# A change to a kernel

A Trainium2 kernel in raw Bass. Each change is traced through the code before it is run; then its result is given, and at the end why.

## The inputs

From the reference program:

~~~python
kernel_name = 'mk_recurrent_d1_jaxref_r8_3e0b0f'
~~~

The reference program's inputs, by name, type and shape:

~~~text
L0_attn_x: float32 [8, 512, 128]
L0_attn_Wq: float32 [128, 128]
L0_attn_Wk: float32 [128, 128]
L0_attn_Wv: float32 [128, 128]
L0_attn_Wo: float32 [128, 128]
L0_attn_compressibility: float32 [16, 1, 1]
L0_attn_phase_threshold: float32 [16, 1, 1]
L0_ffn_norm1_w: float32 [128]
L0_ffn_norm2_w: float32 [128]
L0_ffn_wq: float32 [128, 128]
L0_ffn_wk: float32 [128, 128]
L0_ffn_wv: float32 [128, 128]
L0_ffn_wo: float32 [128, 128]
L0_ffn_router_w: float32 [128, 8]
L0_ffn_sh_gate: float32 [128, 256]
L0_ffn_sh_up: float32 [128, 256]
L0_ffn_sh_down: float32 [256, 128]
L0_ffn_e_gate: float32 [8, 128, 256]
L0_ffn_e_up: float32 [8, 128, 256]
L0_ffn_e_down: float32 [8, 256, 128]
~~~

## The kernel

This version passes the check below. Parts that the changes do not touch are left out, as marked.

~~~python
import concourse.bass as bass
from concourse import mybir
from contextlib import ExitStack
B, L, D = 8, 512, 128
H, HD = 16, 8
E, F = 8, 256
NE = E + 1
NT = L // 128
NG = H // 4
VW = 12
NFH = F // 128
PAIRS = [(0, 0), (0, 1), (0, 2), (1, 0), (1, 1), (2, 0)]
HP = H // 2
HALF = 64
ROW_ADD = HD * len(PAIRS)
RUNS = {"X": (0, 4), "Y": (4, 6), "Z": (6, 8)}
MASKED = -10000.0
NEVER = -1e30
STAGE1 = [(g, "all", [j]) for g in range(NG) for j in range(NT)]
STAGE2 = [(g, kind, js) for g in range(NG) for kind, js in (("first", [0]), ("second", [1]), ("rest", [3, 2]))]
ATTENTION = STAGE1 + STAGE2
N1, UNITS = len(STAGE1), len(ATTENTION)
SLOTS = 4
def width(n):
    _g, kind, js = ATTENTION[n]
    return L if kind == "all" else sum(L - 128 * j for j in js)
MAX = {run: [("max", 2 * hp + r, t) for hp in range(*pairs) for t in range(NT) for r in range(2)] for run, pairs in RUNS.items()}
EXPERT, END = UNITS, UNITS + NE
PLACES = {n: [] for n in range(END + 1)}
def spread(work, counts):
    at = 0
    for n, count in counts.items():
        PLACES[n] += work[at:at + count]
        at += count
    assert at == len(work)
spread(MAX["Y"], {0: 1, 1: 4, 2: 4, 3: 4, 4: 3})
spread(MAX["Z"], {4: 1, 5: 3, 6: 4, 7: 4, 8: 4})
# ... lines 38 to 59 left out
AHEAD = {"xnT", "hT", "Q2", "K2", "V2", "Q1", "K1", "V1", "maxT_X", *MAX["X"]}
class Uses:
    def __init__(self, own, following, before=(0, 0)):
        self.places = {n: [w for w in work if (following if w in AHEAD else own)] for n, work in PLACES.items()}
        self.order = [w for n in sorted(self.places) for w in self.places[n]]
        self.at = {name: n for n, name in enumerate(self.order)}
        self.total = [(len(self.order) + 1) // 2, len(self.order) // 2]
        self.before = before
    def __call__(self, name):
        n = self.at[name]
        return n % 2, self.before[n % 2] + n // 2
    def row(self, it):
        later = Uses.__new__(Uses)
        later.places, later.order, later.at, later.total = self.places, self.order, self.at, self.total
        later.before = tuple(b + it * t for b, t in zip(self.before, self.total))
        return later
FIRST = Uses(False, True)
LOOP = Uses(True, True, FIRST.total)
LAST = Uses(True, False, LOOP.row(B - 1).before)
S_USES = UNITS + NE
O_USES = (2 * NG // 2 + 1, 2 * NG // 2)
WEIGHED = 2 * len(STAGE2)
DOWNS = NE + 1
DEPTH = 3
DVE_FIRST, DVE_ROW = 39, 55
SPLIT_STEPS = 8
def program(nc, x, par, n1w, n2w, w1, w2, router, w_gu, w_dn, out):
# ... lines 87 to 89 left out
    with ctx_:
        def sb(name, shape, t=fp32):
            return ctx_.enter_context(nc.sbuf_tensor(name, shape, t))
        def sem(name):
            return ctx_.enter_context(nc.semaphore(name))
        xin = sb("xin", [128, NT, D])
        xres = sb("xres", [128, NT, D])
        xn = sb("xn", [128, NT, D])
        ht = sb("ht", [128, NT, D])
        x1 = sb("x1", [128, NT, D])
        h2t = sb("h2t", [128, NT, D])
        ctxs = ht
        ctxT = sb("ctxT", [128, L])
        xnT = sb("xnT", [128, L])
        hT = sb("hT", [128, L])
        h2T = sb("h2T", [128, L])
        h2hi = sb("h2hi", [128, L], fp32r)
        h2lo = sb("h2lo", [128, L], fp32r)
        sT = sb("sT", [128, L])
        gT = h2T
        corr = h2T[:, :].rearrange("p (t d) -> p t d", t=NT)
        split = [sb(f"split{i}", [128, L]) for i in range(2)]
        parts = [sb(f"parts{i}", [128, 3, L], bf16) for i in range(2)]
        stack = {n: sb("stack" + n, [128, HP, L], bf16) for n in ("Q2", "K2", "Q1", "K1")}
        V2 = sb("V2", [128, NT, H, VW])
        V1 = sb("V1", [128, NT, H, VW])
        PT = sb("PT", [128, SLOTS, 4 * L])
        AB = [PT[:, i, 0:NFH * L] for i in range(DEPTH)]
        CB = sb("CB", [128, E, L])
        OS = sb("OS", [128, NG, L])
        cT = sb("cT", [E, L])
        wgu_hi = sb("wgu_hi", [128, NE, 2 * F], fp32r)
        wgu_lo = sb("wgu_lo", [128, NE, 2 * F], fp32r)
        wdn = sb("wdn", [128, NE, NFH, D])
        w1s = sb("w1s", [128, 4, D])
        w2s = sb("w2s", [128, 4, D])
        rts = sb("rts", [128, E])
        n1s = sb("n1s", [128, 1])
        n2s = sb("n2s", [128, 1])
        ident = sb("ident", [128, 128])
        identb = sb("identb", [128, 128], bf16)
        below = sb("below", [128, 128])
        never = sb("never", [128, 128], bf16)
        ones = sb("ones", [128, 128])
        nmax = sb("nmax", [128, 2, HP, NT])
        count = {run: 2 * (p1 - p0) * NT for run, (p0, p1) in RUNS.items()}
        mh = {run: sb("mh" + run, [128, 2, n], bf16) for run, n in count.items()}
        mT = {run: sb("mT" + run, [2 * n, 128], bf16) for run, n in count.items()}
        stats = sb("stats", [128, NT, 6])
        mv = sb("mv", [128, NT, 2])
        root = sb("root", [128, 3, NT])
        rinv = sb("rinv", [128, 3, NT])
        newton = sb("newton", [128, 2, NT])
        ssum = sb("ssum", [128, NT])
        rden = sb("rden", [128, NT, H])
        dsum = sb("dsum", [128, NT, H])
        dcorr = sb("dcorr", [128, NT, H])
        cneg = sb("cneg", [128, H])
        qs1 = sb("qs1", [128, 1])
        pars = sb("pars", [128, 2, H + 1])
        pt = [sb(f"pt{i}", [128, H + 1]) for i in range(8)]
        bparts = sb("bparts", [128, 3, H])
        bsplit = sb("bsplit", [128, 3, H], bf16)
        brow = sb("brow", [128, HP])
        iota_i = sb("iota_i", [128, E], dt.int32)
        rest_i = sb("rest_i", [128, NT], dt.int32)
        iota_f = sb("iota_f", [128, E])
        rest_f = sb("rest_f", [128, NT])
        lmax = sb("lmax", [128, NT])
        ld = sb("ld", [128, NT, E])
        lp = sb("lp", [128, NT, E])
        lq = sb("lq", [128, NT, E])
        lsum = sb("lsum", [128, NT])
        wgap = sb("wgap", [128, NT])
        top = sb("top", [128, NT, 8])
        topi = sb("topi", [128, NT, 8], dt.uint32)
        topf = sb("topf", [128, NT, 8])
        dtop = sb("dtop", [128, NT])
        wtop = sb("wtop", [128, 2, NT])
        comb = sb("comb", [128, NT, E])
        gu_raw = [PT[:, 2 * i:2 * i + 2, :].rearrange("p s n -> p (s n)")[:, 4096 - NE * F:4096]
                  .rearrange("p (e n) -> p e n", e=NE) for i in range(2)]
        scratch = {n: nc.dram_tensor("scr" + n, [3, 128, L], bf16).ap() for n in stack}
        weights_of = nc.dram_tensor("scrC", [E, L], fp32).ap()
        def pb(name, cols):
            return ctx_.enter_context(nc.psum_tensor(name, [128, cols], fp32))
        S = [pb("S0", 1024), pb("S1", 1024)]
        O = [pb("O0", 512), pb("O1", 512)]
        M = [pb("M0", 512), pb("M1", 512)]
        s_full, s_read = [sem("s_full0"), sem("s_full1")], [sem("s_read0"), sem("s_read1")]
        m_full, m_read = [sem("m_full0"), sem("m_full1")], [sem("m_read0"), sem("m_read1")]
        o_read = [sem("o_read0"), sem("o_read1")]
        pv_done = sem("pv_done")
        weighed = sem("weighed")
        cb_stored, cb_full = sem("cb_stored"), [sem(f"cb_full{e}") for e in range(E)]
        routed = sem("routed")
        routed_last = sem("routed_last")
        down_done = sem("down_done")
        xn_ready, h_ready, h2_ready, h2r_ready = (sem(n) for n in ("xn_ready", "h_ready", "h2_ready", "h2r_ready"))
        squared = sem("squared")
        exps_ready, gap_ready, top_ready, comb_ready = (sem(n) for n in ("exps_ready", "gap_ready", "top_ready", "comb_ready"))
        parts_ready, prod_ready = sem("parts_ready"), sem("prod_ready")
        max_ready = {run: sem("max_ready" + run) for run in RUNS}
        stored = {n: sem("stored" + n) for n in stack}
        stacked = {n: sem("stacked" + n) for n in stack}
        row_in = {run: sem("row_in" + run) for run in RUNS}
        xin_in, xres_in, written = sem("xin_in"), sem("xres_in"), sem("written")
        par_in, w_in, gu_in, dn_in = sem("par_in"), sem("w_in"), sem("gu_in"), sem("dn_in")
        n_in = sem("n_in")
        gu_hi, scaled = sem("gu_hi"), sem("scaled")
        dve_step, pool_step = sem("dve_step"), sem("pool_step")
        passed = sem("passed")
        carried = sem("carried")
        gated = sem("gated")
        cleared, shaped, counted, kset, setup, tau_step = (
            sem(n) for n in ("cleared", "shaped", "counted", "kset", "setup", "tau_step"))
        x_t = x.rearrange("b (t p) d -> b p t d", p=128)
        out_t = out.rearrange("b (t p) d -> b p t d", p=128)
        block = ctx_.enter_context(nc.Block())
        def full(u, name):
            k, n = u(name)
            return m_full[k], n + 1
        def read(u, name):
            k, n = u(name)
            return m_read[k], n + 2
        def free(u, name):
            k, n = u(name)
            return m_read[k], n + 1
        def wait_apart(engine, semaphore, value):
            engine.wait_ge(semaphore, value)
            engine.sem_inc(passed, 1)
        def score_use(it, n):
            return n % 2, it * S_USES + n // 2
        def acc_use(it, G):
            return G % 2, it * O_USES[G % 2] + G // 2
        @block.sync
        def _(sp):
            sp.dma_start(xin[:, :, :], x_t[0]).then_inc(xin_in, 16)
            sp.dma_start(pars[:, :, :], par).then_inc(par_in, 16)
            sp.dma_start(n1s[:, :], n1w).then_inc(n_in, 16)
            sp.dma_start(n2s[:, :], n2w).then_inc(n_in, 16)
            sp.dma_start(rts[:, :], router).then_inc(w_in, 16)
            def restack(names, first, bt):
                for i, name in enumerate(names):
                    sp.wait_ge(parts_ready, bt * 4 + first + i + 1)
                    sp.dma_start(scratch[name].rearrange("a p n -> p a n"), parts[(first + i) % 2][:, :, :]).then_inc(stored[name], 16)
                for name in names:
                    side = 0 if name[0] == "Q" else 1
                    sp.wait_ge(stored[name], bt * 16 + 16)
                    for r in range(2):
                        for c, pair in enumerate(PAIRS):
                            sp.dma_start(stack[name][HALF * r + HD * c:HALF * r + HD * c + HD, :, :],
                                         scratch[name][pair[side]].rearrange("(h r d) n -> r d h n", r=2, d=HD)[r])\
                                .then_inc(stacked[name], 16)
            def maxima_rows(run):
                per, (p0, p1) = count[run] // 2, RUNS[run]
                for part in range(2):
                    for r in range(2):
                        at, i = HALF * r + ROW_ADD + part, 2 * part + r
                        sp.dma_start(stack["Q2"][at:at + 1, p0:p1, :].rearrange("o h (t n) -> o (h t) n", n=128),
                                     mT[run][i * per:(i + 1) * per, :]).then_inc(row_in[run], 16)
            def prepare(u, bt, it=None):
                if it is None:
                    restack(("Q2", "K2"), 0, bt)
                    sp.wait_ge(setup, 2)
                    restack(("Q1", "K1"), 2, bt)
                else:
                    for k in range(2):
                        wait_apart(sp, s_full[k], it * S_USES + N1)
                    restack(("Q2",), 0, bt)
                    restack(("K2",), 1, bt)
                    for k in range(2):
                        wait_apart(sp, s_full[k], it * S_USES + UNITS)
                    spread_weights(u, it)
                    restack(("Q1",), 2, bt)
                    restack(("K1",), 3, bt)
                wait_apart(sp, *read(u, "maxT_X"))
                maxima_rows("X")
            def spread_weights(u, it):
                wait_apart(sp, *read(u, "combT"))
                sp.dma_start(weights_of, cT[:, :]).then_inc(cb_stored, 16)
                wait_apart(sp, cb_stored, it * 16 + 16)
                for e in range(E):
                    sp.dma_start(CB[:, e, :], weights_of[e:e + 1, :].broadcast_to([128, L])).then_inc(cb_full[e], 16)
            def row(u, it, following):
                if following:
                    wait_apart(sp, h_ready, it + 1)
                    sp.dma_start(xin[:, :, :], x_t[bass.ds(it + 1, 1)].rearrange("o p t d -> (o p) t d")).then_inc(xin_in, 16)
                sp.dma_start(xres[:, :, :], x_t[bass.ds(it, 1)].rearrange("o p t d -> (o p) t d")).then_inc(xres_in, 16)
                for run in ("Y", "Z"):
                    wait_apart(sp, *read(u, "maxT_" + run))
                    maxima_rows(run)
                if following:
                    prepare(u, it + 1, it)
                else:
                    spread_weights(u, it)
                wait_apart(sp, *read(u, "outT"))
                sp.dma_start(out_t[bass.ds(it, 1)].rearrange("o p t d -> (o p) t d"), xres[:, :, :]).then_inc(written, 16)
                wait_apart(sp, written, it * 16 + 16)
            sp.wait_ge(kset, 2)
            prepare(FIRST, 0)
            for it in range(B - 1):
                row(LOOP.row(it), it, True)
            row(LAST, B - 1, False)
        @block.gpsimd
        def _(pool):
            g = nc.gpsimd
            g.memset(ident[:, :], 0.0).then_inc(cleared, 1)
            g.memset(below[:, :], 1.0).then_inc(cleared, 1)
            g.memset(bparts[:, :, :], 1.0).then_inc(cleared, 1)
            g.memset(ones[:, :], 1.0).then_inc(shaped, 1)
# ... lines 301 to 303 left out
            g.affine_select(out=ident[:, :], in_=ident[:, :], compare_op=ALU.not_equal, fill=1.0, base=0,
                            pattern=[[-1, 128]], channel_multiplier=1).then_inc(shaped, 1)
            g.affine_select(out=below[:, :], in_=below[:, :], compare_op=ALU.is_gt, fill=0.0, base=0,
                            pattern=[[-1, 128]], channel_multiplier=1).then_inc(shaped, 1)
            bp = bparts[:, :, :].rearrange("p a (h r) -> p a h r", r=2)
            g.affine_select(out=bp, in_=bp, compare_op=ALU.is_equal, fill=0.0, base=-ROW_ADD,
                            pattern=[[-1, 3], [0, HP], [-HALF, 2]], channel_multiplier=1).then_inc(shaped, 1)
            g.memset(stack["K2"][:, :, :].bitcast(dt.uint32), 0x3F803F80).then_inc(kset, 1)
            g.memset(stack["Q2"][:, :, :].bitcast(dt.uint32), 0).then_inc(kset, 1)
            def split_steps(u, name, bt, following):
                i = ("Q2", "K2", "Q1", "K1").index(name)
                s, p, c = split[i % 2], parts[i % 2], bt * SPLIT_STEPS + 2 * i
                wait_apart(pool, *read(u, name))
                g.tensor_tensor(s[:, :], s[:, :], p[:, 0, :], ALU.subtract).then_inc(pool_step, 1)
                yield
                wait_apart(pool, pool_step, c + 1)
                g.tensor_tensor(p[:, 1, :], s[:, :], ones[:, 0:1].broadcast_to([128, L]), ALU.mult).then_inc(pool_step, 1)
                yield
                wait_apart(pool, pool_step, c + 2)
                g.tensor_tensor(p[:, 2, :], s[:, :], p[:, 1, :], ALU.subtract).then_inc(parts_ready, 1)
                yield
            def weigh_expert(it, e):
                k, c = score_use(it, 2 * (EXPERT + e) + 1)
                pool.wait_ge(s_read[k], c + 2)
                pool.wait_ge(cb_full[e - 1], it * 16 + 16)
                a = AB[e % DEPTH].rearrange("p (f n) -> p f n", f=NFH)
                w = CB[:, e - 1, :].unsqueeze(1).broadcast_to([128, NFH, L])
                g.tensor_tensor(a, a, w, ALU.mult).then_inc(routed, 1)
            def row(u, it, following):
                wait_apart(pool, xn_ready, it + 1)
                wait_apart(pool, down_done, it * DOWNS + DEPTH)
                g.tensor_scalar(x1[:, :, :], xn[:, :, :], 1.0, None, ALU.mult).then_inc(carried, 1)
                for n in range(N1, UNITS):
                    if following and n == 18:
                        steps = split_steps(u, "Q2", it + 1, True)
                    if following and n == 21:
                        steps = split_steps(u, "K2", it + 1, True)
                    if following and 18 <= n < 24:
                        next(steps)
                for e in range(1, NE - 1):
                    if following and e < 3:
                        for _step in split_steps(u, ("Q1", "K1")[e - 1], it + 1, True):
                            pass
                    weigh_expert(it, e)
            pool.wait_ge(kset, 2)
            for name in ("Q2", "K2", "Q1", "K1"):
                for _step in split_steps(FIRST, name, 0, False):
                    pass
            pool.wait_ge(gu_hi, 2)
# ... lines 353 to 355 left out
            for it in range(B - 1):
                row(LOOP.row(it), it, True)
            row(LAST, B - 1, False)
        @block.scalar
        def _(act):
# ... lines 361 to 363 left out
            def tau():
                act.wait_ge(par_in, 16)
                for raw, w in zip(gu_raw, (w_gu[:, :, 0, :], w_gu[:, :, 1, :])):
                    act.dma_start(raw, w).then_inc(gu_in, 16)
                act.dma_start(wdn[:, :, :, :], w_dn).then_inc(dn_in, 16)
                a.activation(pt[0][:, :], pars[:, 0, :], ACT.Abs).then_inc(tau_step, 1)
                act.wait_ge(tau_step, 1)
                a.activation(pt[1][:, :], pt[0][:, :], ACT.Exp, scale=-1.0).then_inc(tau_step, 1)
                act.wait_ge(tau_step, 3)
                a.activation(pt[3][:, :], pt[2][:, :], ACT.Ln).then_inc(tau_step, 1)
            def evacuate(u, name, dst, **scale):
                k, _n = u(name)
                act.wait_ge(*full(u, name))
                a.activation(dst, M[k][0:dst.shape[0], 0:dst.shape[-1]], ACT.Identity, **scale).then_inc(m_read[k], 1)
            def copy_v(u, name, V):
                k, _n = u(name)
                act.wait_ge(*full(u, name))
                a.activation(V[:, :, :, 0:HD], M[k][:, :].rearrange("p (t h d) -> p t h d", t=NT, h=H),
                             ACT.Copy).then_inc(m_read[k], 1)
            def projection(u, name, bt):
                i = ("Q2", "K2", "Q1", "K1").index(name)
                k, _n = u(name)
                scale = {"Q2": {"scale": HD ** -0.5}, "Q1": {"scale": qs1[:, :]}}.get(name, {})
                if i >= 2:
                    act.wait_ge(stored[("Q2", "K2")[i - 2]], bt * 16 + 16)
                elif not isinstance(bt, int) or bt > 0:
                    act.wait_ge(stored[("Q1", "K1")[i]], bt * 16)
                act.wait_ge(*full(u, name))
                a.activation(split[i % 2][:, :], M[k][:, :], ACT.Identity, **scale)
                a.activation(parts[i % 2][:, 0, :], M[k][:, :], ACT.Identity, **scale).then_inc(m_read[k], 1)
# ... lines 394 to 413 left out
            def acc_out(it, G):
                k, _c = acc_use(it, G)
                last = NT * G + NT - 1 if G < NG else N1 + 3 * (G - NG) + 2
                act.wait_ge(pv_done, it * UNITS + last + 1 + SLOTS)
                a.activation(OS[:, G % NG, :], O[k][:, :], ACT.Copy).then_inc(o_read[k], 1)
            def weights(it, n, q):
                w = width(n)
                if q == 0:
                    act.wait_ge(pv_done, it * UNITS + n + 1)
                if q == 0 and n in (0, 2):
                    act.wait_ge(down_done, it * DOWNS + n + 1)
                k, c = score_use(it, 2 * n + q)
                act.wait_ge(s_full[k], c + 1)
                a.activation(PT[:, n % SLOTS, 2 * q * w:2 * q * w + 2 * w].rearrange("p (r n) -> p r n", r=2),
                             S[k][:, :].rearrange("p (r n) -> p r n", r=2)[:, :, 0:w],
                             ACT.Exp if n < N1 else ACT.Sigmoid).then_inc(s_read[k], 1)
# ... lines 430 to 483 left out
            for it in range(B - 1):
                row(LOOP.row(it), it, True)
            row(LAST, B - 1, False)
        @block.vector
        def _(dve):
            v = nc.vector
            steps = [0, 0]
            def step(ins, apart=False):
                ins.then_inc(dve_step, 1)
                steps[0] += 1
                if apart:
                    wait_apart(dve, dve_step, steps[1] + steps[0])
                else:
                    dve.wait_ge(dve_step, steps[1] + steps[0])
            def norm_stats(bt):
                dve.wait_ge(xin_in, bt * 16 + 16)
                for t in range(NT):
                    last = v.bn_stats(stats[:, t, :], xin[:, t, :])
                step(last, apart=True)
                for t in range(NT):
                    last = v.bn_aggr(mv[:, t, :], stats[:, t, :])
                step(last)
                v.tensor_scalar(root[:, 0, :], mv[:, :, 1], 1e-5, None, ALU.add)
                step(v.tensor_scalar(root[:, 1, :], mv[:, :, 1], 1.0 + 1e-6, 1e-11, ALU.mult, ALU.add))
                inverse_root(rinv[:, 0:2, :], root[:, 0:2, :], newton[:, :, :])
            def inverse_root(y, x, t):
                step(v.tensor_scalar(y.bitcast(dt.int32), x.bitcast(dt.int32), 1, None, ALU.logical_shift_right))
                step(v.tensor_scalar(y.bitcast(dt.int32), y.bitcast(dt.int32), -1.0, 1597463007.0, ALU.mult, ALU.add))
                for _i in range(3):
                    step(v.tensor_tensor(t, y, x, ALU.mult))
                    step(v.scalar_tensor_tensor(t, t, -0.5, y, ALU.mult, ALU.mult))
                    step(v.scalar_tensor_tensor(y, t, 1.5, y, ALU.add, ALU.mult))
            def norm_apply(bt):
                for dst, i, ready in ((xn, 0, xn_ready), (ht, 1, h_ready)):
                    for t in range(NT):
                        last = v.tensor_scalar(dst[:, t, :], xin[:, t, :], mv[:, t, 0:1], rinv[:, i, t:t + 1],
                                               ALU.subtract, ALU.mult)
                    last.then_inc(ready, 1)
            def maximum(u, name):
                _m, h, t = name
                k, _n = u(name)
                dve.wait_ge(*full(u, name))
                v.tensor_reduce(nmax[:, h % 2, h // 2, t:t + 1], M[k][:, :], AX.X, ALU.max, negate=True).then_inc(m_read[k], 1)
            def maxima_parts(u, run):
                blocks, dst, ready = MAX[run], mh[run], max_ready[run]
                for b in blocks[-2:]:
                    dve.wait_ge(*read(u, b))
                p0, p1 = RUNS[run]
                src = nmax[:, :, p0:p1, :].rearrange("p r h t -> p r (h t)")
                hi, lo = (dst[:, part, :].rearrange("p (r n) -> p r n", r=2) for part in range(2))
                step(v.tensor_copy(hi, src))
                v.tensor_tensor(lo, src, hi, ALU.subtract).then_inc(ready, 1)
# ... lines 536 to 552 left out
            def weigh(it, n, q):
                k, c = score_use(it, 2 * n + q)
                dve.wait_ge(s_read[k], c + 2)
                w = width(n)
                p = PT[:, n % SLOTS, 2 * q * w:2 * q * w + 2 * w]
                v.scalar_tensor_tensor(p, p, 1.0, p, ALU.subtract, ALU.mult).then_inc(weighed, 1)
            def router(u, it):
# ... lines 560 to 563 left out
                step(v.reciprocal(lsum[:, :], lsum[:, :]))
                step(v.tensor_tensor(lp[:, :, :], lp[:, :, :], lsum[:, :].unsqueeze(2).broadcast_to([128, NT, E]), ALU.mult), apart=True)
                for t in range(NT):
                    last = v.max(top[:, t, :], lp[:, t, :])
# ... lines 568 to 573 left out
            def combine(it):
                dve.wait_ge(top_ready, it + 1)
                for i, half in ((0, 0.5), (1, -0.5)):
                    last = v.tensor_scalar(wtop[:, i, :], wgap[:, :], half, 0.5, ALU.mult, ALU.add)
                step(last)
                shape = [128, NT, E]
                for i, dst in ((0, lp), (1, lq)):
                    step(v.tensor_tensor(dst[:, :, :], iota_f[:, :].unsqueeze(1).broadcast_to(shape),
                                         topf[:, :, i:i + 1].broadcast_to(shape), ALU.is_equal))
                    step(v.tensor_tensor(dst[:, :, :], dst[:, :, :], wtop[:, i, :].unsqueeze(2).broadcast_to(shape), ALU.mult))
                v.tensor_tensor(comb[:, :, :], lp[:, :, :], lq[:, :, :], ALU.add).then_inc(comb_ready, 1)
# ... lines 585 to 614 left out
            def row(u, it, following):
# ... lines 616 to 628 left out
                for n in range(N1, UNITS):
# ... lines 630 to 633 left out
                    if n == 24:
# ... lines 635 to 637 left out
                        for t in range(NT):
                            last = v.tensor_scalar(h2t[:, t, :], x1[:, t, :], rinv[:, 2, t:t + 1], None, ALU.mult)
                        last.then_inc(h2_ready, 1)
                    if n == 26:
# ... lines 642 to 645 left out
                for e in range(NE):
# ... lines 647 to 659 left out
                    if e > 0:
                        for name in work[early:]:
                            take(u, it, name)
                    if following and EXPERT + e == last_x:
                        maxima_parts(u, "X")
                dve.wait_ge(s_read[1], it * S_USES + S_USES + 1)
# ... lines 666 to 675 left out
                v.tensor_tensor(xres[:, :, :].rearrange("p t d -> p (t d)"), M[k][:, :],
                                xres[:, :, :].rearrange("p t d -> p (t d)"), ALU.add).then_inc(m_read[k], 1)
                assert steps[0] <= DVE_ROW and (not following or steps[0] == DVE_ROW), steps
            for k in range(2):
                dve.sem_inc(m_read[k], 1)
                dve.sem_inc(s_read[k], 1)
            norm_stats(0)
            norm_apply(0)
            dve.wait_ge(tau_step, 2)
            v.tensor_scalar(pt[2][:, :], pt[1][:, :], 1.0, None, ALU.add).then_inc(tau_step, 1)
            v.memset(V2[:, :, :, :], 0.0)
            step(v.memset(V1[:, :, :, :], 0.0))
            v.memset(V2[:, :, :, HD:HD + 1], 1.0)
            v.memset(V1[:, :, :, HD:HD + 1], 1.0).then_inc(setup, 1)
            dve.wait_ge(tau_step, 4)
            step(v.tensor_scalar(pt[4][:, :], pt[2][:, :], -1.0, None, ALU.add))
            step(v.tensor_scalar(pt[5][:, :], pt[4][:, :], 0.0, None, ALU.is_equal))
            step(v.tensor_tensor(pt[6][:, :], pt[4][:, :], pt[5][:, :], ALU.add))
            step(v.reciprocal(pt[6][:, :], pt[6][:, :]))
            step(v.tensor_tensor(pt[6][:, :], pt[6][:, :], pt[3][:, :], ALU.mult))
            step(v.tensor_tensor(pt[6][:, :], pt[6][:, :], pt[5][:, :], ALU.add))
            step(v.tensor_tensor(pt[6][:, :], pt[6][:, :], pt[1][:, :], ALU.mult))
            step(v.scalar_tensor_tensor(pt[6][:, :], pars[:, 0, :], 0.0, pt[6][:, :], ALU.max, ALU.add))
            step(v.tensor_scalar(pt[6][:, :], pt[6][:, :], 1e-6, None, ALU.add))
            step(v.reciprocal(pt[5][:, :], pt[6][:, :]))
            step(v.tensor_scalar(pt[3][:, :], pt[5][:, :], 2.0, None, ALU.mult))
            v.tensor_scalar(qs1[:, :], pt[3][:, H:H + 1], HD ** -0.5, None, ALU.mult).then_inc(scaled, 1)
            step(v.scalar_tensor_tensor(pt[4][:, :], pars[:, 1, :], -1.0, pt[3][:, :], ALU.mult, ALU.mult))
            v.scalar_tensor_tensor(pt[6][:, :], pt[3][:, :], MASKED, pt[4][:, :], ALU.mult, ALU.add).then_inc(tau_step, 1)
            step(v.tensor_copy(bsplit[:, 0, :], pt[4][:, 0:H]))
            step(v.tensor_tensor(pt[5][:, 0:H], pt[4][:, 0:H], bsplit[:, 0, :], ALU.subtract))
            step(v.tensor_copy(bsplit[:, 1, :], pt[5][:, 0:H]))
            step(v.tensor_tensor(bsplit[:, 2, :], pt[5][:, 0:H], bsplit[:, 1, :], ALU.subtract))
            for k in range(2):
                v.memset(O[k][:, :], 0.0).then_inc(o_read[k], 1)
            v.memset(stack["K1"][:, :, :].bitcast(dt.uint32), 0x3F803F80)
            dve.wait_ge(shaped, 4)
            step(v.tensor_tensor(bparts[:, :, :], bparts[:, :, :], bsplit[:, :, :], ALU.mult))
            step(v.tensor_reduce(brow[:, :], bparts[:, :, :].rearrange("p a (h r) -> p h a r", r=2), AX.XY, ALU.add))
            v.tensor_copy(stack["Q1"][:, :, :], brow[:, :].unsqueeze(2).broadcast_to([128, HP, L])).then_inc(setup, 1)
            dve.wait_ge(counted, 2)
            v.tensor_copy(iota_f[:, :], iota_i[:, :])
            step(v.tensor_copy(rest_f[:, :], rest_i[:, :]))
            dve.wait_ge(tau_step, 6)
            step(v.scalar_tensor_tensor(cneg[:, :], pt[7][:, 0:H], 1.0, pt[7][:, 0:H], ALU.subtract, ALU.mult))
            step(v.tensor_tensor(dcorr[:, :, :], rest_f[:, :].unsqueeze(2).broadcast_to([128, NT, H]),
                                 cneg[:, :].unsqueeze(1).broadcast_to([128, NT, H]), ALU.mult))
            step(v.tensor_scalar(dcorr[:, :, :], dcorr[:, :, :], -2.5e-7, None, ALU.add))
            v.tensor_scalar(never[:, :], below[:, :], NEVER, None, ALU.mult)
            step(v.tensor_copy(identb[:, :], ident[:, :]))
            dve.sem_inc(down_done, DEPTH)
            for name in MAX["X"]:
                maximum(FIRST, name)
            maxima_parts(FIRST, "X")
            assert steps[0] == DVE_FIRST, steps[0]
            steps[1] = DVE_FIRST
            for it in range(B - 1):
                steps[1] = DVE_FIRST + it * DVE_ROW
                row(LOOP.row(it), it, True)
            steps[1] = DVE_FIRST + (B - 1) * DVE_ROW
            row(LAST, B - 1, False)
        @block.tensor
        def _(pe):
            t_ = nc.tensor
            order, current = [], [None]
            def begin(u, name):
                order.append(name)
                assert u.order[len(order) - 1] == name, (name, u.order[len(order) - 1])
                k, _n = u(name)
                pe.wait_ge(*free(u, name))
                return k
            def transposed(u, name, src):
                k = begin(u, name)
                for t in range(NT):
                    last = t_.transpose(M[k][:, t * 128:t * 128 + 128], src[:, t, :], ident[:, :])
                last.then_inc(m_full[k], 1)
            def projected(u, name, w, src):
                k = begin(u, name)
                t_.matmul(M[k][:, :], w, src[:, :], start=True, stop=True).then_inc(m_full[k], 1)
            def projected_v(u, name, w, src):
                k = begin(u, name)
                for t in range(NT):
                    last = t_.matmul(M[k][:, t * 128:t * 128 + 128], src[:, t * 128:t * 128 + 128], w, start=True, stop=True)
                last.then_inc(m_full[k], 1)
            def maximum(u, name):
                k = begin(u, name)
                _m, h, t = name
                a, hp = HALF * (h % 2), h // 2
                t_.matmul(M[k][:, :], stack["Q2"][a:a + ROW_ADD, hp, t * 128:t * 128 + 128], stack["K2"][a:a + ROW_ADD, hp, :],
                          start=True, stop=True).then_inc(m_full[k], 1)
            def maxima_T(u, name, src, ready, n):
                pe.wait_ge(ready, n + 1)
                k = begin(u, name)
                t_.matmul(M[k][0:src.shape[1] * src.shape[2], 0:128], src[:, :, :], identb[:, :], start=True, stop=True)\
                    .then_inc(m_full[k], 1)
            def out_T(u, name, t):
                k = begin(u, (name, t))
                for hg in range(NG):
                    last = t_.transpose(M[k][:, hg * 128:hg * 128 + 128], OS[:, hg, t * 128:t * 128 + 128], ident[:, :])
                last.then_inc(m_full[k], 1)
            def scores(it, n, q):
                k, c = score_use(it, 2 * n + q)
                pe.wait_ge(s_read[k], c + 1)
                g, _kind, js = ATTENTION[n]
                key, query = ("K2", "Q2") if n < N1 else ("K1", "Q1")
                hp, at = 2 * g + q, 0
                if n >= N1:
                    for j in js:
                        for r in range(2):
                            t_.matmul(S[k][:, 512 * r + at:512 * r + at + 128], identb[:, :], never[:, :],
                                      start=(j == js[0]), stop=False, skip_group_check=True)
                        at += L - 128 * j
                    at = 0
                for j in js:
                    i0 = 0 if n < N1 else 128 * j
                    for r in range(2):
                        rows = slice(HALF * r, HALF * r + HALF)
                        last = t_.matmul(S[k][:, 512 * r + at:512 * r + at + L - i0],
                                         stack[key][rows, hp, 128 * j:128 * j + 128],
                                         stack[query][rows, hp, i0:L], start=n < N1, stop=True, skip_group_check=n >= N1)
                    at += L - i0
                last.then_inc(s_full[k], 1)
            def with_v(it, n, half=None):
                g, _kind, js = ATTENTION[n]
                G, V, w = (g, V2, width(n)) if n < N1 else (NG + g, V1, width(n))
                k, c = acc_use(it, G)
                if js[0] == 0:
                    pe.wait_ge(o_read[k], c + 1)
                if n >= N1:
                    pe.wait_ge(weighed, it * WEIGHED + 2 * (n - N1) + 2)
                elif half != 1:
                    for i in range(2):
                        pe.wait_ge(s_read[i], it * S_USES + n + 2)
                at = 0
                for j in js:
                    i0, i1 = (128 * j if n >= N1 else 0, L) if half is None else (half * L // 2, (half + 1) * L // 2)
                    if n < N1:
                        at = i0
                    for q in range(4):
                        last = t_.matmul(O[k][32 * q:32 * q + VW, i0:i1], V[:, j, 4 * g + q, :],
                                         PT[:, n % SLOTS, w * q + at:w * q + at + i1 - i0],
                                         start=(j == 0), stop=(NT - 1 in js and j == js[-1] and half != 0))
                    at += i1 - i0
                if half != 0:
                    last.then_inc(pv_done, 1)
            def second_product(it, e):
                if e == 0:
                    pe.wait_ge(o_read[0], it * O_USES[0] + NG + 1)
                    k, c = score_use(it, 2 * EXPERT + 1)
                    pe.wait_ge(s_read[k], c + 2)
                else:
                    pe.wait_ge(*((routed, it * (E - 1) + e) if e < NE - 1 else (routed_last, it + 1)))
                for f in range(NFH):
                    last = t_.matmul(O[0][:, :], wdn[:, e, f, :], AB[e % DEPTH][:, f * 512:f * 512 + 512],
                                     start=(e == 0 and f == 0), stop=(e == NE - 1 and f == NFH - 1))
                    if f == 0:
                        yield
                last.then_inc(down_done, 1)
                yield
            def expert(it, e):
                for i in range(2):
                    k, c = score_use(it, 2 * (EXPERT + e) + i)
                    pe.wait_ge(s_read[k], c + 1)
                    for f in range(NFH):
                        cols = slice(i * F + f * 128, i * F + f * 128 + 128)
                        dst = S[k][:, f * 512:f * 512 + 512]
                        t_.matmul(dst, wgu_hi[:, e, cols], h2hi[:, :], start=True, stop=False)
                        t_.matmul(dst, wgu_hi[:, e, cols], h2lo[:, :], start=False, stop=False)
                        last = t_.matmul(dst, wgu_lo[:, e, cols], h2hi[:, :], start=False, stop=True)
                        if f == NFH - 1:
                            last.then_inc(s_full[k], 1)
# ... lines 847 to 849 left out
            def wait_read(u, earlier, name):
                if u(earlier)[0] != u(name)[0]:
                    pe.wait_ge(*read(u, earlier))
            def work(u, it, name):
                bt = it + 1
                if name[0] == "max":
                    if name == MAX["X"][0]:
                        for n in ("Q2", "K2"):
                            pe.wait_ge(stacked[n], (bt + 1) * 32 * len(PAIRS))
                    maximum(u, name)
                elif name[:5] == "maxT_":
                    run = name[5]
                    maxima_T(u, name, mh[run], max_ready[run], bt if run == "X" else it)
                elif name == "xnT":
                    pe.wait_ge(xn_ready, bt + 1)
                    transposed(u, name, xn)
                elif name == "hT":
                    pe.wait_ge(h_ready, bt + 1)
                    transposed(u, name, ht)
                elif name in ("Q2", "K2", "Q1", "K1"):
                    if name == "Q2":
                        if u is FIRST:
                            pe.wait_ge(w_in, 48)
                        wait_read(u, "xnT", name)
                        wait_read(u, "hT", name)
# ... lines 875 to 878 left out
                elif name[0] in ("oT2", "oT1"):
                    if name[1] == 0:
                        done = NG // 2 if name[0] == "oT2" else NG
                        pe.wait_ge(o_read[0], it * O_USES[0] + done + 1)
                        pe.wait_ge(o_read[1], it * O_USES[1] + done + 1)
                    out_T(u, *name)
                elif name == "ctxT2":
# ... lines 886 to 888 left out
                elif name == "ctxT1":
                    pe.wait_ge(gated, (it + 1) * NT)
                    transposed(u, name, ctxs)
                elif name in ("proj2", "proj1"):
# ... lines 893 to 897 left out
                elif name == "h2T":
                    pe.wait_ge(h2_ready, it + 1)
                    transposed(u, name, h2t)
                elif name == "logits":
                    wait_read(u, "h2T", name)
                    k = begin(u, name)
                    for t in range(NT):
                        last = t_.matmul(M[k][:, t * E:t * E + E], h2T[:, t * 128:t * 128 + 128], rts[:, :], start=True, stop=True)
                    last.then_inc(m_full[k], 1)
                elif name == "suffix":
                    k = begin(u, name)
                    for t in range(NT):
                        for j in range(t, NT):
                            last = t_.matmul(M[k][:, t * 128:t * 128 + 128], (below if j == t else ones)[:, :],
                                             V1[:, j, :, 0:HD], start=(j == t), stop=(j == NT - 1))
                    last.then_inc(m_full[k], 1)
                elif name == "combT":
                    pe.wait_ge(comb_ready, it + 1)
                    k = begin(u, name)
                    for t in range(NT):
                        last = t_.matmul(M[k][0:E, t * 128:t * 128 + 128], comb[:, t, :], ident[:, :], start=True, stop=True)
                    last.then_inc(m_full[k], 1)
                elif name == "outT":
                    pe.wait_ge(prod_ready, it + 1)
                    k = begin(u, name)
                    for t in range(NT):
                        last = t_.transpose(M[k][:, t * 128:t * 128 + 128], gT[:, t * 128:t * 128 + 128], ident[:, :])
                    last.then_inc(m_full[k], 1)
            def first_scores(it):
                pe.wait_ge(row_in["X"], (it + 1) * 64)
                for q in range(2):
                    scores(it, 0, q)
            def row(u, it, following):
                order.clear()
                current[0] = u
                v_at = {n: n - 2 for n in range(2, N1 + 2)} | {n: n - 3 for n in range(N1 + 3, UNITS)}
                for n in range(UNITS):
                    if n == N1 - 1:
                        pe.wait_ge(setup, 2)
                    for run, (p0, _p1) in RUNS.items():
                        if n == NT * (p0 // 2) and n:
                            pe.wait_ge(row_in[run], (it + 1) * 64)
                    if n == N1:
                        for name in ("Q1", "K1"):
                            pe.wait_ge(stacked[name], (it + 1) * 32 * len(PAIRS))
                    names = u.places[n]
                    for i in range(4):
                        if i % 2 == 0:
                            if n:
                                scores(it, n, i // 2)
                        elif v_at.get(n, N1) < N1 and v_at[n] % NT > 0:
                            with_v(it, v_at[n], i // 2)
                        elif n in v_at and i == 1:
                            with_v(it, v_at[n])
                        for name in names[len(names) * i // 4:len(names) * (i + 1) // 4]:
                            work(u, it, name)
                with_v(it, UNITS - 3)
                pe.wait_ge(h2r_ready, it + 1)
                for e in range(NE):
                    names = u.places[EXPERT + e]
                    steps = 6 if e >= 2 else 4
                    for i, _step in enumerate(expert(it, e)):
                        if e == 0 and i < 2:
                            with_v(it, UNITS - 2 + i)
                        for name in names[len(names) * i // steps:len(names) * (i + 1) // steps]:
                            work(u, it, name)
                for _step in second_product(it, NE - 2):
                    pass
                for t in range(NT):
                    last = t_.matmul(O[0][:, t * 128:t * 128 + 128], x1[:, t, :], ident[:, :], start=False, stop=False)
                last.then_inc(down_done, 1)
                for _step in second_product(it, NE - 1):
                    pass
                if following:
                    first_scores(it + 1)
                work(u, it, "outT")
                assert order == u.order
            pe.wait_ge(shaped, 4)
            for n in FIRST.places:
                for name in FIRST.places[n]:
                    work(FIRST, -1, name)
            pe.wait_ge(dn_in, 16)
            pe.wait_ge(pv_done, SLOTS)
            first_scores(0)
            for it in range(B - 1):
                row(LOOP.row(it), it, True)
            row(LAST, B - 1, False)
_INS = ["x", "par", "n1w", "n2w", "w1", "w2", "router", "w_gu", "w_dn"]
def kernel(L0_attn_x, L0_attn_Wq, L0_attn_Wk, L0_attn_Wv, L0_attn_Wo, L0_attn_compressibility, L0_attn_phase_threshold,
# ... lines 987 to 992 left out
    def per_head(v):
        v = np.asarray(v).reshape(H)
        return np.concatenate([np.broadcast_to(v, (128, H)), np.repeat(v, HD)[:, None]], axis=1)
    gate = np.concatenate([np.asarray(L0_ffn_sh_gate)[None], np.asarray(L0_ffn_e_gate)])
    up = np.concatenate([np.asarray(L0_ffn_sh_up)[None], np.asarray(L0_ffn_e_up)])
    down = np.concatenate([np.asarray(L0_ffn_sh_down)[None], np.asarray(L0_ffn_e_down)])
    arrays = {
        "x": np.asarray(L0_attn_x),
        "par": np.stack([per_head(L0_attn_compressibility), per_head(L0_attn_phase_threshold)], axis=1),
        "n1w": np.asarray(L0_ffn_norm1_w)[:, None],
        "n2w": np.asarray(L0_ffn_norm2_w)[:, None],
        "w1": np.stack([np.asarray(w).T for w in (L0_attn_Wq, L0_attn_Wk, L0_attn_Wv, L0_attn_Wo)], axis=1),
        "w2": np.stack([np.asarray(w) for w in (L0_ffn_wq, L0_ffn_wk, L0_ffn_wv, L0_ffn_wo)], axis=1),
# ... lines 1006 to 1009 left out
    arrays = {n: np.ascontiguousarray(a) for n, a in arrays.items()}
    nc = bacc.Bacc("TRN2", target_bir_lowering=False, num_devices=1)
    args = [nc.dram_tensor("in_" + n, arrays[n].shape, mb.dt.from_np(arrays[n].dtype), kind="ExternalInput").ap() for n in _INS]
    out = nc.dram_tensor("out_0", (B, L, D), mb.dt.float32, kind="ExternalOutput").ap()
# ... lines 1014 to 1017 left out
~~~

## The check

Each version is built for the chip and then run in the instruction-level simulator with its race detector on. The run must end, and the outputs must be finite and agree with the reference within bounds. A version can fail by a data race, a semaphore race, a deadlock, NaN or inf, wrong values, a read of memory that it has not written, or a refusal by the build. The simulator fills memory that was never written with NaN and refuses most reads of bytes that still belong to an earlier tile. The race detector takes semaphore waits and drains, with what follows from them, as order. Queue order serves between TensorE's matmuls and transposes, except in the row-tile case below; on another engine it does not order a compute instruction's write after an earlier compute instruction's read, whatever the distance. It also counts as data races, when nothing orders them, two engines on one PSUM bank and 32-partition quadrant, reads included; two matmuls from different row tiles of one tiling mode into one bank and quadrant; and two Pool instructions in which different Q7 cores both read or both write the same 16 partitions, the cores being counted from each operand's start partition. A wait on an engine's compute instruction covers its earlier compute instructions. Most reads of SBUF or PSUM bytes last written under another tensor's name are refused, padding included.

## Change 1, to the kernel above

~~~diff
--- before.py
+++ after.py
@@ -129,7 +129,8 @@
         ident = sb("ident", [128, 128])
         identb = sb("identb", [128, 128], bf16)
         below = sb("below", [128, 128])
-        never = sb("never", [128, 128], bf16)
+        never = sb("never", [128, 2, 128], bf16)
+        identh = sb("identh", [128, 128], bf16)
         ones = sb("ones", [128, 128])
         nmax = sb("nmax", [128, 2, HP, NT])
         count = {run: 2 * (p1 - p0) * NT for run, (p0, p1) in RUNS.items()}
@@ -201,6 +202,7 @@
         passed = sem("passed")
         carried = sem("carried")
         gated = sem("gated")
+        mask_made, mask_in = sem("mask_made"), sem("mask_in")
         cleared, shaped, counted, kset, setup, tau_step = (
             sem(n) for n in ("cleared", "shaped", "counted", "kset", "setup", "tau_step"))
         x_t = x.rearrange("b (t p) d -> b p t d", p=128)
@@ -253,6 +255,11 @@
                     restack(("Q2", "K2"), 0, bt)
                     sp.wait_ge(setup, 2)
                     restack(("Q1", "K1"), 2, bt)
+                    sp.wait_ge(mask_made, 1)
+                    for r in range(2):
+                        here, there = slice(HALF * r, HALF * r + HALF), slice(HALF - HALF * r, 2 * HALF - HALF * r)
+                        sp.dma_start(identh[here, :], identb[there, :]).then_inc(mask_in, 16)
+                        sp.dma_start(never[here, 1, :], never[there, 0, :]).then_inc(mask_in, 16)
                 else:
                     for k in range(2):
                         wait_apart(sp, s_full[k], it * S_USES + N1)
@@ -721,8 +728,9 @@
             step(v.tensor_tensor(dcorr[:, :, :], rest_f[:, :].unsqueeze(2).broadcast_to([128, NT, H]),
                                  cneg[:, :].unsqueeze(1).broadcast_to([128, NT, H]), ALU.mult))
             step(v.tensor_scalar(dcorr[:, :, :], dcorr[:, :, :], -2.5e-7, None, ALU.add))
-            v.tensor_scalar(never[:, :], below[:, :], NEVER, None, ALU.mult)
+            v.tensor_scalar(never[:, 0, :], below[:, :], NEVER, None, ALU.mult)
             step(v.tensor_copy(identb[:, :], ident[:, :]))
+            dve.sem_inc(mask_made, 1)
             dve.sem_inc(down_done, DEPTH)
             for name in MAX["X"]:
                 maximum(FIRST, name)
@@ -781,9 +789,11 @@
                 hp, at = 2 * g + q, 0
                 if n >= N1:
                     for j in js:
-                        for r in range(2):
-                            t_.matmul(S[k][:, 512 * r + at:512 * r + at + 128], identb[:, :], never[:, :],
-                                      start=(j == js[0]), stop=False, skip_group_check=True)
+                        for part in range(2):
+                            for r in range(2):
+                                rows = slice(HALF * r, HALF * r + HALF)
+                                t_.matmul(S[k][:, 512 * r + at:512 * r + at + 128], (identb, identh)[part][rows, :], never[rows, part, :],
+                                          start=(j == js[0] and part == 0), stop=False, skip_group_check=True)
                         at += L - 128 * j
                     at = 0
                 for j in js:
@@ -934,6 +944,7 @@
                 for n in range(UNITS):
                     if n == N1 - 1:
                         pe.wait_ge(setup, 2)
+                        pe.wait_ge(mask_in, 64)
                     for run, (p0, _p1) in RUNS.items():
                         if n == NT * (p0 // 2) and n:
                             pe.wait_ge(row_in[run], (it + 1) * 64)
~~~

### Trace

1. Hunks in order.
(a) `never` grows from [128, 128] to [128, 2, 128] bf16, and `identh` [128, 128] bf16 is new.
(b) Two new semaphores, `mask_made` and `mask_in`.
(c) `prepare(FIRST, 0)` on the sync queue waits on `mask_made`, then issues four SBUF-to-SBUF copies, each adding 16 to `mask_in`.
(d) VectorE writes `never[:, 0, :]` and increments `mask_made` after the `identb` copy.
(e) In `scores`, each K=128 mask matmul becomes two K=64 matmuls (`part` 0 and 1), for both values of `r`, into `S[k]`.
(f) TensorE waits for `mask_in` at 64 when n is 15.

2. Space. The printed tensors add up per partition as follows.
- The six [128, NT, D] tiles take 12288 bytes. ctxT, xnT, hT and h2T take 8192; h2hi and h2lo 4096; sT 2048; split 4096; parts 6144. Running total: 36864.
- The four stacks take 32768, V2 and V1 6144, PT 32768, CB 16384, OS 8192 and cT 2048. Running total: 135168.
- The gate/up weights take 36864, wdn 9216, and w1s with w2s 4096. Running total: 185344.
- The remaining small tensors add about 6.6 KB, giving roughly 191.9 KB in decimal.

The growth is 256 bytes for `never` and 256 for `identh`. The Trainium skill's SBUF page gives about 208 KiB usable, which is 212992 bytes, so about 20 KB stays free. Roughly seventy semaphores plus two remain below the 256 on the core, of which some are reserved.

3. Which bytes do the copies move?
- r=0: `here` is 0:64, and `there` is slice(64, 128).
- r=1: `here` is 64:128, and `there` is slice(0, 64).

So `identh[0:64]` receives `identb[64:128]` and `identh[64:128]` receives `identb[0:64]`. `never[:, 1, :]` receives the two halves of `never[:, 0, :]` exchanged in the same way. Both halves of both destinations are written in full under their own names. Each source and destination is [64, 128] bf16, so shapes and dtypes agree and no cast is asked of the sync queue. The destination `never[here, 1, :]` shares no byte with the source `never[there, 0, :]`: the partitions differ and so do the columns.

4. Are the sources complete when the copies start? VectorE issues `v.tensor_scalar(never[:, 0, :], ...)` with no wait of its own, then `step(v.tensor_copy(identb[:, :], ident[:, :]))`, then `dve.sem_inc(mask_made, 1)`. A bare sequencer increment is no completion signal by itself; the PSUM page of the Trainium skill warns of exactly that for a trailing nop. Here, however, `step` puts `dve.wait_ge(dve_step, ...)` between the copy and the increment. The wait is on the copy's own completion increment, and it covers the earlier `never` write as well. The increment therefore follows both writes. The number of `step` calls is unchanged, so `assert steps[0] == DVE_FIRST` is undisturbed.

5. Could `sp.wait_ge(mask_made, 1)` close a cycle? It stands after both restacks and before `wait_apart(sp, *read(u, "maxT_X"))`.
- Before the increment, VectorE waits on `shaped`, `counted`, `tau_step` and `par_in`-driven work. ScalarE's left-out setup lines lie in that chain.
- The old code made sync wait at the same place for `maxT_X` to be read. That needs `max_ready["X"]`, which VectorE raises in `maxima_parts(FIRST, "X")`, later in its stream than `mask_made`.
- No sync instruction other than the mask copies lies between the new wait and that old one. The stacks that the X maxima need are issued before both.

Sync therefore waits for an earlier event than the one it already waited for, and nothing VectorE needs has moved behind it. No cycle arises.

6. Is the count right? Two values of r times two copies times 16 gives 64, and `pe.wait_ge(mask_in, 64)` asks for the full sum. The DMA page's warning concerns intermediate values with several DMAs on one semaphore; here every contributor must be finished before 64 shows. `prepare` takes the `it is None` branch only once, so no further increments come. In later rows the wait is already met. The wait on `mask_made` at 1 has one increment. No semaphore race is found.

7. Does TensorE read the new bytes only after that wait? Masked scores run for n ≥ N1, and N1 is 16. In `row`, n=15 executes `pe.wait_ge(mask_in, 64)` before its scores, and `scores(it, 16, 0)` comes in the next trip. `first_scores` uses only n=0, which takes no mask branch. `identb` and `never[:, 0, :]` are ordered through VectorE, `mask_made` and the copies. No printed code writes any of them again, so no write-after-read arises.

8. Do the two parts rebuild the mask? For bank r, part 0 sums over k in rows r: identity[k, m] times never[k, n], giving the mask on output partitions of half r and zeros on the other half. Part 1 reads `identh` and `never[rows, 1]`, which hold the other half's rows, and supplies the mask there. The sum is the old identity-times-mask product. Each element gets one nonzero term times 1.0 plus zeros, so -1e30 rounded to bf16 is unchanged and stays finite.

9. Accumulation flags, at "first", js=[0]. Part 0 has start=True for r=0 in bank 0 and r=1 in bank 1. Each clears its own 2 KiB bank and writes 128 columns on all 128 partitions, since the stationary still has 128 columns. Part 1 has start=False, finds bits set and adds. The score matmul then adds on columns 0..127 and overwrites 128..511, where the bits are clear.

At "rest", js=[3, 2]:
- j=3: start only at part 0, at=0.
- j=2: at becomes 128. Part 0 with start=False finds cleared bits on 128..255 and overwrites; part 1 adds.
- Scores: j=3 covers 0..127, and j=2 covers 128..383, of which 256..383 is overwritten.

Should start also have been given to part 1? It would erase part 0; the condition `part == 0` avoids that. The last unit, n=27, has the same js and the same trips.

10. Row tiles and banks. K=64 at partition 0 or 64 gives two row tiles that can run together. Does either bank receive both? `S[k][:, 512 * r + at: ...]` puts r=0 wholly in the first 2 KiB bank and r=1 in the second; at + 128 never exceeds 256. The following score matmuls use the same `rows` for the same r. So within a bank all matmuls of this mode come from one row tile, and part 1 reuses the row tile of part 0: that is why the halves were exchanged by copy. Stage 1 uses the same pairing, and expert matmuls use the full array. Both operands start on the same partition, which makes the tile position legal. `pe.wait_ge(s_read[k], c + 1)` still precedes the first write, and `s_full` still rides on the last score matmul.

11. Other uses of `never`: lines partly left out in `row`, `take`, `work`, `expert`, `router`, `kernel` and `attention_out` cannot be examined, and nothing printed reads it elsewhere. `identb` keeps its shape for `maxima_T`.

12. Forecast. No fault was found. The riskiest access is TensorE's read of `identh` and `never[:, 1, :]` at n=16, closed by `pe.wait_ge(mask_in, 64)` at n=15. The row-tile hazard is closed by `512 * r` together with `rows` of the same r. The version is expected to pass.

Verdict before the run: it passes the check (chance of passing: 91 in 100).

### Result

The version passed the check. It also gave the right result on a Trainium2 chip.

## Why change 1 passed

A near version failed with a data race:

~~~text
PsumBankConflict: PSUM bank conflict (core 0): PE WRITE(S0) and the earlier PE WRITE(S0) both use PSUM bank 0, partitions 0-31, and nothing orders them: the earlier instruction is PE instruction #248 and engine PE is only synchronized with PE instructions through #237. PSUM collision: two Tensor Engine matmuls from different row tiles (stationary operands at SBUF partitions 0 and 64, tiling mode 64x128) write the same PSUM bank quadrant (partitions 0-127 and 0-127) without ordering. The PE array runs different row tiles of one tiling mode concurrently; on trn2 this is NRT error 1004 (PSUM_COLLISION) at 4 or more fp32 columns per matmul and silently wrong sums at 1-2 columns.
[cut]
~~~

From that version to this one (the hunks that bear on the fault; 2 others are left out):

~~~diff
--- before.py
+++ after.py
@@ -130,5 +130,6 @@
         identb = sb("identb", [128, 128], bf16)
         below = sb("below", [128, 128])
-        never = sb("never", [128, 128], bf16)
+        never = sb("never", [128, 2, 128], bf16)
+        identh = sb("identh", [128, 128], bf16)
         ones = sb("ones", [128, 128])
         nmax = sb("nmax", [128, 2, HP, NT])
@@ -254,4 +256,9 @@
                     sp.wait_ge(setup, 2)
                     restack(("Q1", "K1"), 2, bt)
+                    sp.wait_ge(mask_made, 1)
+                    for r in range(2):
+                        here, there = slice(HALF * r, HALF * r + HALF), slice(HALF - HALF * r, 2 * HALF - HALF * r)
+                        sp.dma_start(identh[here, :], identb[there, :]).then_inc(mask_in, 16)
+                        sp.dma_start(never[here, 1, :], never[there, 0, :]).then_inc(mask_in, 16)
                 else:
                     for k in range(2):
@@ -782,9 +790,9 @@
                 if n >= N1:
                     for j in js:
-                        for first in range(2):
+                        for part in range(2):
                             for r in range(2):
-                                rows = slice(HALF * (r ^ first), HALF * (r ^ first) + HALF)
-                                t_.matmul(S[k][:, 512 * r + at:512 * r + at + 128], identb[rows, :], never[rows, :],
-                                          start=(j == js[0] and first == 0), stop=False, skip_group_check=True)
+                                rows = slice(HALF * r, HALF * r + HALF)
+                                t_.matmul(S[k][:, 512 * r + at:512 * r + at + 128], (identb, identh)[part][rows, :], never[rows, part, :],
+                                          start=(j == js[0] and part == 0), stop=False, skip_group_check=True)
                         at += L - 128 * j
                     at = 0
@@ -937,4 +945,5 @@
                     if n == N1 - 1:
                         pe.wait_ge(setup, 2)
+                        pe.wait_ge(mask_in, 64)
                     for run, (p0, _p1) in RUNS.items():
                         if n == NT * (p0 // 2) and n:
~~~

The tightest spot is the mask pass. Halving K gives two row tiles, at SBUF partitions 0 and 64, that may run concurrently, and each half-K product writes all 128 output partitions but carries mask values on only 64 of them. Both parts must therefore reach every bank.

The near version did that with `HALF * (r ^ first)`: the bank at `512 * r` received row tile r, then the other one. The message names two such PE writes to S0, bank 0, stationary operands at partitions 0 and 64, tiling mode 64x128. The pair is likely the r = 0 mask matmuls of `first` 0 and 1; the message gives no source line.

This version uses `rows = slice(HALF * r, HALF * r + HALF)` for both parts, and the score matmul uses the same rows, so a bank sees one row tile. The other half's data comes through `identh` and `never[rows, 1, :]`, copied across partitions once, with `pe.wait_ge(mask_in, 64)` covering all four copies.

The deciding rule is in the message and the Trainium skill's PSUM page: TensorE writes from different row tiles of one tiling mode can collide in one bank and quadrant, and software has to keep them apart. The original K=128 mask matmul used the whole array, so its mask writes were not a row tile of this mode.

The trace in hindsight. The forecast was right. Step 10 decided it: it tied `512 * r` to `rows` of the same r and gave the reason for the exchanged halves; the near run confirms that reason.

Step 8 is false in "Each element gets one nonzero term": `below` keeps 1.0 only below the diagonal, so elements on and above it get only zeros. The mask product is still exact.

Recounted and sound: 4 copies times 16 is 64; N1 is 16; for js [3, 2] the mask columns end at 256 and the scores at 384; about 20 KB stays free.

Step 5 leaned on left-out ScalarE setup lines for the absence of a cycle, and step 11 on other unseen lines; the completed run settles both doubts. The chip result separately supports the row-tile layout.

To carry over. When a full-K TensorE matmul is split into row tiles, check that every matmul of one tiling mode into one PSUM bank and quadrant, the following accumulations included, starts at the same SBUF row tile, unless a wait or an explicit drain orders it after the other row tile's matmuls. Where operands are moved across partitions to achieve that, check that the first read waits for the full sum of the copies.
